# A change to a kernel

A Trainium2 kernel in raw Bass for eight cores. Each change is traced through the code before it is run; then its result is given, and at the end why.

## The inputs

The reference program's inputs, by name, type and shape, before any split over the cores:

~~~text
x: float32 [16, 128, 256]
ctx_2048: float32 [16, 128, 256]
mask_1x1x2048x2048_if1: int32 [1, 1, 256, 256]
mask_BxS2_bk0: bool [16, 128]
L0_attn_slope_rate: float32 [16, 1, 1]
L0_attn_w_qkv: float32 [6144, 256]
L0_attn_w_gate: float32 [2048, 256]
L0_attn_w_out: float32 [256, 2048]
L0_attn_norm_w: float32 [2048]
L0_xattn_wq: float32 [128, 128]
L0_xattn_bq: float32 [128]
L0_xattn_wk: float32 [128, 128]
L0_xattn_bk: float32 [128]
L0_xattn_wv: float32 [128, 128]
L0_xattn_bv: float32 [128]
L0_xattn_wo: float32 [128, 128]
L0_xattn_bo: float32 [128]
L0_ffn_gate_w: float32 [8, 256]
L0_ffn_shared_wg: float32 [352, 256]
L0_ffn_shared_wu: float32 [352, 256]
L0_ffn_shared_wd: float32 [256, 352]
L0_ffn_exp_wg: float32 [8, 176, 256]
L0_ffn_exp_wu: float32 [8, 176, 256]
L0_ffn_exp_wd: float32 [8, 256, 176]
L1_attn_Wq: float32 [256, 2048]
L1_attn_Wk: float32 [256, 1024]
L1_attn_Wv: float32 [256, 1024]
L1_attn_Wg: float32 [256, 8]
L1_attn_Wc: float32 [2048, 256]
L1_attn_bc: float32 [256]
L1_xattn_wq: float32 [256, 2048]
L1_xattn_wk: float32 [256, 512]
L1_xattn_wv: float32 [256, 512]
L1_xattn_wo: float32 [2048, 256]
L1_xattn_wk_ctx: float32 [256, 512]
L1_xattn_wv_ctx: float32 [256, 512]
L1_xattn_q_norm_w: float32 [128]
L1_xattn_k_norm_w: float32 [128]
L1_ffn_W_router: float32 [256, 8]
L1_ffn_W_gate: float32 [256, 688]
L1_ffn_W_up: float32 [256, 688]
L1_ffn_W_down: float32 [688, 256]
L1_ffn_sA_gate: float32 [256, 8]
L1_ffn_sB_gate: float32 [8, 688]
L1_ffn_sA_up: float32 [256, 8]
L1_ffn_sB_up: float32 [8, 688]
L1_ffn_sA_down: float32 [688, 8]
L1_ffn_sB_down: float32 [8, 256]
L1_ffn_A_gate: float32 [8, 256, 8]
L1_ffn_B_gate: float32 [8, 8, 688]
L1_ffn_A_up: float32 [8, 256, 8]
L1_ffn_B_up: float32 [8, 8, 688]
L1_ffn_A_down: float32 [8, 688, 8]
L1_ffn_B_down: float32 [8, 8, 256]
L1_ffn_expert_bias: float32 [8]
L2_attn_Wq: float32 [256, 32, 64]
L2_attn_bq: float32 [32, 64]
L2_attn_Wk: float32 [256, 8, 64]
L2_attn_bk: float32 [8, 64]
L2_attn_Wv: float32 [256, 8, 64]
L2_attn_bv: float32 [8, 64]
L2_attn_Wo: float32 [32, 64, 256]
L2_attn_bo: float32 [256]
L2_attn_sinks: float32 [32]
L2_ffn_A: float32 [8, 64, 256]
L2_ffn_Bw: float32 [8, 256, 64]
L2_ffn_Wg: float32 [8, 256]
L3_attn_Ws: float32 [256, 32]
L3_attn_Wa: float32 [256, 32]
L3_attn_Wo: float32 [256, 256]
L3_attn_bo: float32 [256]
L3_ffn_gate_w: float32 [16, 256]
L3_ffn_w1: float32 [16, 352, 256]
L3_ffn_w2: float32 [16, 256, 176]
L3_ffn_shared_w1: float32 [704, 256]
L3_ffn_shared_w2: float32 [256, 352]
~~~

## The kernel

This version passes the check below. Parts that the changes do not touch are left out, as marked.

~~~python
from contextlib import ExitStack
import concourse.bass as bass
import numpy as np
from concourse import mybir
F32 = mybir.dt.float32
F32R = mybir.dt.float32r
I32 = mybir.dt.int32
U8 = mybir.dt.uint8
ALU = mybir.AluOpType
ACT = mybir.ActivationFunctionType
AX = mybir.AxisListType.X
P = 128
B = 2
D = 256
KD = D // P
N = B * P
# ... lines 17 to 34 left out
class Core:
    def __init__(self, nc, ctx, dram):
# ... lines 37 to 42 left out
        self.bank = [ctx.enter_context(nc.psum_tensor(f"bank{i}", [P, 512], F32)) for i in range(8)]
# ... lines 44 to 46 left out
        self.half = self.sb("half_sb", [P, 4])
# ... lines 48 to 53 left out
        self.x_added, self.stats_done, self.mv_done, self.eps_done, self.rstd_done = (
            own("x_added"), own("norm_stats_done"), own("norm_mv_done"), own("norm_eps_done"), own("norm_rstd_done"))
# ... lines 56 to 59 left out
        self.weights_loaded = {n[2:]: own(f"weights_loaded_{n[2:]}") for n in dram if n.startswith("w_") and n != "w_L0a"}
        self.first_loaded = own("weights_loaded_L0a_first")
        self.pair_loaded = [own(f"weights_loaded_L0a_pair{r}") for r in range(HEAD_PAIRS)]
        self.ident = self.constant("ident")
        self.memory_mask = self.arena[:, MASK_AT:MASK_AT + B * P // 4]
    def sb(self, name, shape, dt=F32, ctx=None):
        return (ctx or self.ctx).enter_context(self.nc.sbuf_tensor(name, shape, dt))
    def sem(self, name):
        self.sems_used += 1
        return self.shared_sems[self.sems_used - 1]
# ... lines 70 to 74 left out
    def x_step(self, b):
        return self.x_added if b < B - 1 else self.sublayer_done
    def constant(self, name):
        lo, hi = CONST_AT[name]
        return self.const[:, lo:hi]
# ... lines 80 to 104 left out
        def carve(*shape):
            size = int(np.prod(shape))
            a = area[:, taken[0]:taken[0] + size]
            taken[0] += size
            assert taken[0] <= hi, (taken[0], hi)
            if len(shape) == 2:
                return a.rearrange("p (a b) -> p a b", a=shape[0])
            if len(shape) == 3:
                return a.rearrange("p (a b c) -> p a b c", a=shape[0], b=shape[1])
            return a
# ... lines 115 to 123 left out
HEAD_PAIRS = 8
# ... lines 125 to 128 left out
    for _ in range(count):
        core.nc.tensor.matmul(bank[:, D:D + P], core.ident, core.ident, start=True, stop=True)
def norm_of(core, n, b):
    at = core.norm_sb[:, n % 2, b, :]
# ... lines 133 to 152 left out
        stats, mv, _ = norm_of(core, n, b)
# ... lines 154 to 165 left out
    stats, mv, _ = norm_of(core, n, B - 1)
    core.nc.vector.bn_aggr(mv, stats).then_inc(core.mv_done, 1)
    for b in range(B):
        _, mv, rstd = norm_of(core, n, b)
# ... lines 170 to 174 left out
    _, _, rstd = norm_of(core, n, b)
    pool.wait_ge(core.eps_done, B * n + b + 1)
    core.nc.gpsimd.tensor_tensor(rstd, rstd, core.half[:, 0:1], ALU.pow).then_inc(core.rstd_done, 1)
def normalise(core, s, tokens=None, before_low=None):
# ... lines 179 to 213 left out
def norm_state(core, name, carve, turn_to_features=True, exact_carve=None):
# ... lines 215 to 223 left out
        self.nc, self.weights, self.width = core.nc, weights, weights.shape[1] // KD
# ... lines 225 to 247 left out
    def __init__(self, core, name, chunks, routed, gated, slots, low_slots, exact_carve, low_carve=None, select_carve=None):
        self.core, self.nc, self.name = core, core.nc, name
# ... lines 250 to 264 left out
        sem = lambda n: core.sem(f"{name}_{n}")
# ... lines 266 to 298 left out
    sem = lambda name: core.sem(f"L0a_{name}")
    carve, exact_carve = core.work("L0a"), core.exact_work()
# ... lines 301 to 305 left out
    qT, kT, gate, ow, sq, z = (carve(2, N) for _ in range(6))
# ... lines 307 to 309 left out
    q_bank, k_bank, _, g_bank, s_bank, o_bank = core.bank_n[0:6]
    v_bank, y_bank = core.bank[2][:, :], core.bank[6][:, :]
# ... lines 312 to 322 left out
    qT_done, kT_done, v_done, gate_done = sem("qT_done"), sem("kT_done"), sem("v_done"), sem("gate_done")
# ... lines 324 to 373 left out
        for step in range(H + 2):
# ... lines 375 to 470 left out
        for step in range(H + 1):
# ... lines 472 to 540 left out
def channel_cross_attention(core):
# ... lines 542 to 544 left out
    SM, PT = 6, 12
# ... lines 546 to 549 left out
    SCALE = 1.0 / float(np.sqrt(np.float32(C)))
    w = core.weights("L0x")
    block = core.sublayer()
    sem = lambda name: core.sem(f"L0x_{name}")
    carve = core.work("L0x")
# ... lines 555 to 563 left out
    sm, probs, pT = carve(SM, 2 * D), carve(SM, 2 * D), carve(PT, 2 * D)
    biased, sin_part = pT, sm
# ... lines 566 to 569 left out
    peak_neg = carve(SM, 2)
    total_inv, oT = carve(2, D), carve(2, D)
    bank = core.bank
    t_bank, o_bank, s_bank = bank[0:2], bank[2:4], bank[4:8]
# ... lines 574 to 579 left out
    cos_done, sin_done, roped = sem("cos_done"), sem("sin_done"), sem("roped")
    v_made, v_done = sem("v_made"), sem("v_done")
# ... lines 582 to 584 left out
    scores_made, masked, peak_done = sem("scores_made"), sem("masked"), sem("peak_done")
    exp_done, p_turned, pT_done, o_made = sem("exp_done"), sem("p_turned"), sem("pT_done"), sem("o_made")
    inverted, oT_done, y_made = sem("inverted"), sem("oT_done"), sem("y_made")
    n_vector, _, _ = normalise(core, s, tokens=q_all)
    both = lambda a: a.rearrange("p b d -> p (b d)")
# ... lines 590 to 660 left out
        for step in range(made_at(SEQS - 1) + 6):
# ... lines 662 to 734 left out
        for step in range(UNITS + PT_LAG):
# ... lines 736 to 768 left out
        cos = core.constant("cos0").unsqueeze(1).to_broadcast([P, 2, D])
        sin = core.constant("sin0").unsqueeze(1).to_broadcast([P, 2, D])
        pair = lambda a: a.rearrange("p (b d) -> p b d", b=2)
# ... lines 772 to 783 left out
        bv = w["bv"].unsqueeze(1).to_broadcast([P, 4, P])
# ... lines 785 to 799 left out
            nc.vector.scalar_tensor_tensor(out=xb, in0=o_bank[i][:, 0:D], scalar=w["bo"], in1=xb,
                                           op0=ALU.add, op1=ALU.add).then_inc(core.x_step(i), 1)
            begin_norm(core, s["n"] + 1, dve, i)
        for step in range(made_at(SEQS - 1) + 8):
# ... lines 804 to 825 left out
def router(core, name, E, top, kind, s, gate_split, carve, exact_carve, bias=None, scale=1.0, floor=0.0, ones=0):
    nc = core.nc
    R, KEPT = E + ones, E + 8 - top
# ... lines 829 to 832 left out
    listed, best, total = carve(B, KEPT), carve(B, 8), carve(B)
    share_parts, shareT = exact_carve(B, P), exact_carve(N)
    assert kind == "sigmoid" or scale == 2.0 ** round(np.log2(scale))
    sem = lambda n: core.sem(f"{name}_{n}")
# ... lines 837 to 920 left out
    sem = lambda n: core.sem(f"{name}_{n}")
    carve = core.work(name)
# ... lines 923 to 930 left out
    g_bank, u_bank, c_bank, y_bank = core.bank_n[0:2], core.bank_n[2:4], core.bank_n[4:6], core.bank[6]
# ... lines 932 to 999 left out
        for step in range(chunks + LAG):
# ... lines 1001 to 1024 left out
        for step in range(chunks + 1):
# ... lines 1026 to 1078 left out
    sem = lambda n: core.sem(f"L2f_{n}")
    carve, exact_carve = core.work("L2f"), core.exact_work(2 * CH * W + 2 * KD * 8 + CH * P)
# ... lines 1081 to 1087 left out
    g_bank, y_bank = core.bank_n[0:CH], core.bank[6]
# ... lines 1089 to 1157 left out
        for _ in r_vector(dve):
# ... lines 1159 to 1177 left out
def power_attention(core):
    nc, HQ, HK, OFFSET, EPS = core.nc, 16, 8, 6.906768, 1e-6
    SCALE = 1.0 / 128 ** 0.5
# ... lines 1181 to 1187 left out
    sem = lambda n: core.sem(f"L1a_{n}")
    carve, exact_carve = core.work("L1a"), core.exact_work()
# ... lines 1190 to 1195 left out
    qT, kT, a, decay = (carve(2, N) for _ in range(4))
# ... lines 1197 to 1200 left out
    q_bank, k_bank, w_bank, s_bank = core.bank_n[0], core.bank_n[1], core.bank[1][:, N:2 * N], core.bank_n[3]
    on_bank, y_bank, v_bank = core.bank[4:6], (core.bank[2][:, :], core.bank[6][:, :]), core.bank[7][:, :]
# ... lines 1203 to 1212 left out
    k_made, v_made, q_made, kT_done, v_done, qT_done = (
        sem("k_made"), sem("v_made"), sem("q_made"), sem("kT_done"), sem("v_done"), sem("qT_done"))
# ... lines 1215 to 1218 left out
    zh_done, zl_done, y_made, x_step = sem("zh_done"), sem("zl_done"), sem("y_made"), sem("x_step")
# ... lines 1220 to 1240 left out
        for step in range(HQ + 2):
# ... lines 1242 to 1263 left out
        for step in range(HQ + 4):
# ... lines 1265 to 1359 left out
        nc.scalar.activation(soft, soft, ACT.Ln, bias=1.0).then_inc(soft_done, 1)
        round_v(0)
        for step in range(HQ + 2):
# ... lines 1363 to 1439 left out
        for step in range(HQ + 4):
# ... lines 1441 to 1480 left out
def rotary_cross_attention(core):
    nc, EPS, HD = core.nc, 1e-6, 128
    w = core.weights("L1x")
    proj = {n: w[n].rearrange("p (k n) -> p k n", k=KD) for n in ("q", "k", "v", "kc", "vc")}
    wo = w["o"].rearrange("p (h n) -> p h n", h=16)
    KINDS = ["k", "kc", "q0", "v", "vc", "q1", "q2", "q3"]
    NP, NU = 2 * len(KINDS), 16
    ROPES = [n for n in range(NP) if KINDS[n % 8][0] != "v"]
    VALUES = [n for n in range(NP) if KINDS[n % 8][0] == "v"]
    NR, NV = len(ROPES), len(VALUES)
    LEAD, LAG_T, LAG_O, LAG_Y, LAG_X = 8, 2, 3, 4, 3
    STEPS = LEAD + NU + LAG_Y
# ... lines 1493 to 1496 left out
    sem = lambda n: core.sem(f"L1x_{n}")
    carve = core.work("L1x")
    s = norm_state(core, "L1x", carve)
    xcur = core.xnT.rearrange("p k b t -> p k (b t)")
    ccur = core.ctxT.rearrange("p k b t -> p k (b t)")
    raw, cos_part, sin_part, turned_in = carve(2, 512), carve(2, 512), carve(2, 512), carve(2, 512)
    square = carve(512)
    sums = carve(2, 24)
    qT, kT, v = carve(2, 16, P), carve(2, 4, 2 * P), carve(2, 2, 512)
    sm, probs, pT, oT = s["xn"].rearrange("p (a b) d -> p a (b d)", a=2), carve(2, 512), carve(2, 512), carve(2, 256)
    peak, peak_neg, total = carve(2, 2), carve(2, 2), carve(2, 2)
# ... lines 1508 to 1510 left out
    p_bank, x_bank, s_bank, t_bank, o_bank, y_bank = (
# ... lines 1512 to 1514 left out
    piece_made, raw_done, square_done, sums_done, factor_done = (
        sem("piece_made"), sem("raw_done"), sem("square_done"), sem("sums_done"), sem("factor_done"))
    reduced, parts_done, roped, rope_turned, rope_done, v_done = (
        sem("reduced"), sem("parts_done"), sem("roped"), sem("rope_turned"), sem("rope_done"), sem("v_done"))
    added = sem("pool_added")
    scores_made, masked, peak_done, exp_done, total_inv, p_done = (
        sem("scores_made"), sem("masked"), sem("peak_done"), sem("exp_done"), sem("total_inv"), sem("p_done"))
    p_turned, pT_done, o_made, oT_done, y_made = (
        sem("p_turned"), sem("pT_done"), sem("o_made"), sem("oT_done"), sem("y_made"))
# ... lines 1524 to 1530 left out
    def _(pool):
        nc.gpsimd.memset(minus_one, -1.0)
        for step in range(LEAD + NU):
            if step in ROPES:
                r, i, kind, n = ROPES.index(step), step // 8, KINDS[step % 8], step
# ... lines 1536 to 1564 left out
    def _(pe):
# ... lines 1566 to 1570 left out
        for step in range(STEPS):
            if step < NP:
                n, i, kind = step, step // 8, KINDS[step % 8]
                src = ccur if kind[-1] == "c" else xcur
# ... lines 1575 to 1611 left out
            if LEAD + LAG_O <= step < LEAD + LAG_O + NU:
# ... lines 1613 to 1618 left out
                for hh in range(2):
                    for c in range(2):
                        kv = m // 2
# ... lines 1622 to 1636 left out
    def _(act):
        context_features(core, None, act, ctx_turned, ctxT_done, core.bank[2:4])
        n_scalar(act)
        for step in range(LEAD + NU + LAG_O):
            if step in ROPES:
                n, r = step, ROPES.index(step)
                act.wait_ge(piece_made, n + 1)
                if r >= 2:
                    act.wait_ge(parts_done, r - 1)
                nc.scalar.copy(raw[:, r % 2, :], p_bank[n % 2][:, :]).then_inc(raw_done, 1)
# ... lines 1647 to 1649 left out
                nc.scalar.activation(square, raw[:, r % 2, :], ACT.Square).then_inc(square_done, 1)
            if step in VALUES:
                n, i = step, step // 8
                act.wait_ge(piece_made, n + 1)
                nc.scalar.copy(v[:, i, 0 if KINDS[n % 8] == "vc" else 1, :], p_bank[n % 2][:, :]).then_inc(v_done, 1)
            if LEAD + LAG_T <= step < LEAD + LAG_T + NU:
                u = step - LEAD - LAG_T
                act.wait_ge(p_turned, u + 1)
                nc.scalar.copy(pT[:, u % 2, :], t_bank[:, :]).then_inc(pT_done, 1)
            if LEAD <= step < LEAD + NU:
                u = step - LEAD
                i, m = u // 8, u % 8
                act.wait_ge(peak_done, u + 1)
                if u >= 2:
                    act.wait_ge(p_turned, u - 1)
                for hh in range(2):
                    h = 2 * m + hh
                    last = nc.scalar.activation(probs[:, u % 2, hh * 256:(hh + 1) * 256], sm[:, u % 2, hh * 256:(hh + 1) * 256],
                                                ACT.Exp, bias=peak_neg[:, u % 2, hh:hh + 1],
                                                scale=sums[:, i, 8 + h:9 + h], accum_out=total[:, u % 2, hh:hh + 1])
                last.then_inc(exp_done, 1)
            if LEAD + LAG_O <= step:
                u = step - LEAD - LAG_O
                act.wait_ge(o_made, u + 1)
                nc.scalar.copy(oT[:, u % 2, :], o_bank[:, 0:256]).then_inc(oT_done, 1)
    @block.vector
    def _(dve):
        n_vector(dve)
        dve.wait_ge(core.weights_loaded["L1x"], 16)
        cos, sin = core.constant("cos1"), core.constant("sin1")
# ... lines 1680 to 1686 left out
        nc.vector.tensor_copy(visible[:, 1, :], core.constant("causal_bias")).then_inc(tables_done, 1)
        dve.wait_ge(tables_done, 1)
        def add_to_x(i):
            dve.wait_ge(y_made, i + 1)
            xb = core.x[:, i, :]
            nc.vector.tensor_tensor(xb, y_bank[i][:, 0:D], xb, ALU.add).then_inc(core.x_step(i), 1)
            begin_norm(core, s["n"] + 1, dve, i)
        for step in range(LEAD + NU):
            if step - LAG_X in ROPES:
                n = step - LAG_X
                r, i, kind = ROPES.index(n), n // 8, KINDS[n % 8]
                dve.wait_ge(rope_turned, r + 1)
# ... lines 1699 to 1703 left out
                nc.vector.tensor_copy(out, heads(x_bank[:, :])).then_inc(rope_done, 1)
            if LEAD <= step:
# ... lines 1706 to 1708 left out
                if u >= 2:
                    dve.wait_ge(exp_done, u - 1)
                dve.wait_ge(factor_done, ready[(i, f"q{m // 2}")])
                for hh in range(2):
                    last = nc.vector.tensor_tensor_reduce(
                        out=sm[:, u % 2, hh * 256:(hh + 1) * 256], in0=s_bank[:, hh * 256:(hh + 1) * 256],
                        in1=visible.rearrange("p a b -> p (a b)"), scale=1.0, scalar=-3e38, op0=ALU.add, op1=ALU.max,
                        accum_out=peak[:, u % 2, hh:hh + 1])
                last.then_inc(masked, 1)
                dve.wait_ge(masked, u + 1)
                nc.vector.scalar_tensor_tensor(out=peak_neg[:, u % 2, :], in0=peak[:, u % 2, :], scalar=-1.0,
                                               in1=sums[:, i, 8 + 2 * m:10 + 2 * m], op0=ALU.mult,
                                               op1=ALU.mult).then_inc(peak_done, 1)
            if step in ROPES:
                r, i, kind = ROPES.index(step), step // 8, KINDS[step % 8]
# ... lines 1724 to 1727 left out
                if r >= 2:
                    dve.wait_ge(roped, r - 1)
                part, src = heads(cos_part[:, r % 2, :]), heads(raw[:, r % 2, :])
                if kind == "kc":
                    last = nc.vector.tensor_tensor(part, src, over(w["kn"]), ALU.mult)
                else:
# ... lines 1734 to 1736 left out
                    last = nc.vector.tensor_tensor(part[:, :, 64:128], src[:, :, 0:64], over(sw[:, 64:128]), ALU.mult)
                last.then_inc(parts_done, 1)
                dve.wait_ge(square_done, r + 1)
                nc.vector.tensor_reduce(into, heads(square), AX, ALU.add).then_inc(reduced, 1)
                dve.wait_ge(reduced, r + 1)
                if kind[0] == "k":
                    nc.vector.tensor_scalar(into, into, 1.0 / HD, EPS, ALU.mult, ALU.add).then_inc(sums_done, 1)
                else:
                    nc.vector.tensor_scalar(into, into, HD * EPS, None, ALU.add).then_inc(sums_done, 1)
            if step == LEAD + 8 + LAG_Y:
# ... lines 1747 to 1786 stand in the diff
    fours = lambda a: a.rearrange("p (m d) -> p m d", m=4)
    @block.sync
    def _(sp):
        sp.dma_start(core.memory_mask.bitcast(U8), core.dram["memory_mask"].to_broadcast([P, B * P])).then_inc(core.mask_loaded, 16)
        for what in LOADS["L2a"]:
            core.load(sp, what)
# ... lines 1793 to 1848 stand in the diff
                pe.wait_ge(p_done, u + 1)
                if u:
                    pe.wait_ge(pT_done, u)
                for e in range(2):
                    for m in range(4):
                        last = nc.tensor.transpose(t_bank[e][:, m * P:(m + 1) * P],
                                                   sm[:, u % SM, e, m * P:(m + 1) * P], core.ident)
# ... lines 1856 to 1884 stand in the diff
                u = SLOT.index(step) - LAG_T
                act.wait_ge(p_turned, u + 1)
                if u:
                    act.wait_ge(o_made, u)
# ... lines 1889 to 1905 stand in the diff
                nc.scalar.copy(oT[:, u % 2, :], o_bank[:, :]).then_inc(oT_done, 1)
        for i in range(AHEAD):
            expert.round(act, i)
    @block.vector
# ... lines 1910 to 1981 stand in the diff
        for i in range(AHEAD):
            expert.rest(dve, nc.vector, i)
        add_to_x(1)
def lora_experts(core):
    nc, CH, R = core.nc, 6, 72
    w = core.weights("L1f")
    IN, DOWN = 2 * KD * P, D + R
    W, SLOTS, ROUTES = IN + DOWN, 4, 9
    chunk_w = w["chunks"].rearrange("p (c f) -> p c f", c=CH)
    block = core.sublayer()
    sem = lambda n: core.sem(f"L1f_{n}")
# ... lines 1993 to 2005 left out
    g_bank, u_bank, y_bank = core.bank_n[0:2], core.bank_n[2:4], core.bank[6]
# ... lines 2007 to 2019 left out
    def _(pool):
        def rest(c):
            pool.wait_ge(wh_done, c + 1)
            nc.gpsimd.tensor_tensor(exact(wl[:, c % SLOTS, :]), chunk_w[:, c, :], wh[:, c % SLOTS, :], ALU.subtract).then_inc(wl_done, 1)
        rest(0)
        pool.wait_ge(ah_done, 1)
        nc.gpsimd.tensor_tensor(exact(al), w["a_in"], ah, ALU.subtract).then_inc(al_done, 1)
# ... lines 2027 to 2149 left out
def token_attention(core, name):
    nc = core.nc
    own = name == "L3a"
    SCALE = 1.0 / float(np.sqrt(32)) if own else 1.0 / 16
# ... lines 2154 to 2158 left out
    sm, pT = carve(B, P), carve(B, P)
    peak, total = carve(B), carve(B)
    s_bank, v_bank, t_bank, y_bank = core.bank[0:2], core.bank[2:4], core.bank[4:6], core.bank[6:8]
# ... lines 2162 to 2171 left out
    sa_made, sa_done, v_made, v_done = sem("sa_made"), sem("sa_done"), sem("v_made"), sem("v_done")
    scores_made, masked, peak_done, peak_negated, exp_done = (
        sem("scores_made"), sem("masked"), sem("peak_done"), sem("peak_negated"), sem("exp_done"))
    inverted, p_done, p_turned, pT_done, y_made, b_added = (
# ... lines 2176 to 2220 left out
    def _(act):
# ... lines 2222 to 2229 left out
        for b in range(B):
            act.wait_ge(peak_negated, b + 1)
            nc.scalar.activation(sm[:, b, :], sm[:, b, :], ACT.Exp, bias=peak[:, b:b + 1], scale=SCALE,
                                 accum_out=total[:, b:b + 1]).then_inc(exp_done, 1)
# ... lines 2234 to 2240 left out
    def _(dve):
# ... lines 2242 to 2279 left out
        for b in range(B):
# ... lines 2281 to 2283 left out
            nc.vector.tensor_tensor(core.x[:, b, :], y_bank[b][:, 0:D], core.x[:, b, :], ALU.add).then_inc(core.x_step(b), 1)
# ... lines 2285 to 2289 left out
def column_cross_attention(core):
    nc = core.nc
    SCALE = 1.0 / 16
# ... lines 2293 to 2297 left out
    sm = carve(B, 2 * D)
    peak, total = carve(B, 2), carve(B, 2)
    s_bank, y_bank = core.bank[2:4], core.bank[4:6]
    scores_made, peak_done, peak_negated, exp_done = sem("scores_made"), sem("peak_done"), sem("peak_negated"), sem("exp_done")
    inverted, p_done, y_made = sem("inverted"), sem("p_done"), sem("y_made")
    n_vector, _, _ = normalise(core, s, tokens=xn)
    expert = core.expert_weights["L3f"]
    halves = lambda a: a.rearrange("p (h d) -> p h d", h=2)
# ... lines 2306 to 2310 left out
    def _(pe):
# ... lines 2312 to 2318 left out
        for b in range(B):
            pe.wait_ge(p_done, b + 1)
# ... lines 2321 to 2325 left out
    def _(act):
        expert.round_select(act)
        for b in range(B):
            act.wait_ge(peak_negated, b + 1)
            for half in range(2):
                part = slice(half * D, (half + 1) * D)
                last = nc.scalar.activation(sm[:, b, part], s_bank[b][:, part], ACT.Exp, bias=peak[:, b, half:half + 1],
                                            scale=SCALE, accum_out=total[:, b, half:half + 1])
            last.then_inc(exp_done, 1)
# ... lines 2335 to 2337 left out
    def _(dve):
        n_vector(dve)
        for b in range(B):
            dve.wait_ge(scores_made, b + 1)
            nc.vector.tensor_reduce(peak[:, b, :], halves(s_bank[b][:, :]), AX, ALU.max).then_inc(peak_done, 1)
            dve.wait_ge(peak_done, b + 1)
            nc.vector.tensor_scalar(peak[:, b, :], peak[:, b, :], -SCALE, None, ALU.mult).then_inc(peak_negated, 1)
        for b in range(B):
            dve.wait_ge(exp_done, b + 1)
            nc.vector.reciprocal(total[:, b, :], total[:, b, :]).then_inc(inverted, 1)
# ... lines 2348 to 2351 left out
            last.then_inc(p_done, 1)
        for b in range(B):
            dve.wait_ge(y_made, b + 1)
            nc.vector.tensor_tensor(core.x[:, b, :], y_bank[b][:, 0:D], core.x[:, b, :], ALU.add).then_inc(core.x_step(b), 1)
# ... lines 2356 to 2365 left out
def constants():
    i = np.arange(P)
    s, t = i[:, None], i[None, :]
    def rope(half, base, dim):
        return np.outer(i.astype(np.float32),
                        (1.0 / np.float32(base) ** (np.arange(0, dim, 2, dtype=np.float32) / dim)).astype(np.float32)[:half])
    parts = {
# ... lines 2373 to 2376 left out
    c, pos = i % 8, np.arange(D, dtype=np.float32)
    theta = (1.0 / np.float32(10000.0) ** (np.arange(0, 4, 2, dtype=np.float32) / 4)).astype(np.float32)
    angle = pos[None, :] * theta[c % 2][:, None]
    parts["cos0"] = np.where(c[:, None] < 4, np.cos(angle), 1.0)
    parts["sin0"] = np.where(c[:, None] < 4, np.sin(angle), 0.0)
    turn = np.zeros((P, P))
    for p in range(P):
        if p % 8 < 2:
            turn[p + 2, p] = -1.0
        elif p % 8 < 4:
            turn[p - 2, p] = 1.0
# ... lines 2388 to 2395 stand in the diff
        at_col += a.shape[1]
    return np.ascontiguousarray(np.concatenate([a.astype(np.float32) for a in parts.values()], 1))
def rows(w):
    w = np.asarray(w)
    k = -(-w.shape[0] // P)
    w = np.concatenate([w, np.zeros((k * P - w.shape[0], w.shape[1]), w.dtype)]) if k * P > w.shape[0] else w
    return w.reshape(k, P, -1).transpose(1, 0, 2).reshape(P, -1)
def on_top(w):
    w = np.asarray(w)
    return np.concatenate([w, np.zeros((P - w.shape[0], w.shape[1]), w.dtype)])
# ... lines 2406 to 2410 left out
def spread(v):
    v = np.asarray(v).reshape(1, -1)
    return np.broadcast_to(v, (P, v.shape[1]))
# ... lines 2414 to 2427 left out
def arrays_of(i):
    T = np.transpose
# ... lines 2430 to 2433 left out
    qkv = rows(T(i["L0_attn_w_qkv"])).reshape(P, KD, HEAD_PAIRS, 2, 3, P)
# ... lines 2435 to 2450 left out
    def chunked(inputs, back):
        parts = [w.transpose(0, 2, 1, 3).reshape(P, w.shape[2], -1) for w in inputs]
# ... lines 2453 to 2466 left out
    out["w_L2f"] = pack("L2f", {
        "router": rows(T(i["L2_ffn_Wg"])),
        "chunks": chunked([rows(T(i["L2_ffn_A"].reshape(-1, D))).reshape(P, KD, -1, P)],
                          rows(i["L2_ffn_Bw"].transpose(0, 2, 1).reshape(-1, D)).reshape(P, -1, D)),
        "select": twice(selector(8, 4 * P, 64))})
    wq, wk, wv = (rows(i["L1_attn_" + n]) for n in ("Wq", "Wk", "Wv"))
    qk = np.concatenate([wq.reshape(P, KD, 8, 2, P), wk.reshape(P, KD, 8, 1, P)], 3).transpose(0, 2, 3, 1, 4).reshape(P, -1)
    out["w_L1a"] = pack("L1a", {
        "qk": qk, "v": wv.reshape(P, KD, 4, 2 * P).transpose(0, 2, 1, 3).reshape(P, -1), "g": rows(i["L1_attn_Wg"]),
        "c": rows(i["L1_attn_Wc"]), "bc": spread(i["L1_attn_bc"])})
# ... lines 2477 to 2495 stand in the diff
    g = {n[7:]: v for n, v in i.items() if n.startswith("L1_ffn_")}
    hid = lambda a: rows(wide(a, f)).reshape(P, KD, 6, P)
    out["w_L1f"] = pack("L1f", {
        "router": rows(g["W_router"]), "bias": spread(g["expert_bias"]),
        "chunks": chunked([hid(g["W_gate"]), hid(g["W_up"])],
                          np.concatenate([rows(g["W_down"]).reshape(P, 6, -1), rows(rank(g["A_down"], g["sA_down"])).reshape(P, 6, -1)], 2)),
        "a_in": np.concatenate([rows(rank(g["A_gate"], g["sA_gate"])), rows(rank(g["A_up"], g["sA_up"]))], 1),
        "b_gate": on_top(wide(back(g["B_gate"], g["sB_gate"]), f)), "b_up": on_top(wide(back(g["B_up"], g["sB_up"]), f)),
        "b_down": on_top(back(g["B_down"], g["sB_down"])), "select": twice(selector(9, 72, 8))})
    both = np.concatenate([rows(i[f"L3_attn_W{n}"]).reshape(P, KD, 32) for n in "sa"], 2).reshape(P, -1)
# ... lines 2506 to 2508 left out
CORES = 8
# ... lines 2510 to 2560 left out
def kernel(**inputs):
# ... lines 2562 to 2572 left out
    parts = [r.results[c]["out_x"].reshape(P, B, D).transpose(1, 0, 2) for c in range(CORES)]
    return np.concatenate(parts, 0)
~~~

## The check

Each version is built for the chip and then run in the instruction-level simulator with its race detector on. The run must end, and the outputs must be finite and agree with the reference within bounds. A version can fail by a data race, a semaphore race, a deadlock, NaN or inf, wrong values, a read of memory that it has not written, or a refusal by the build. The simulator fills memory that was never written with NaN and refuses most reads of bytes that still belong to an earlier tile. The race detector takes semaphore waits and drains, with what follows from them, as order. Queue order serves between TensorE's matmuls and transposes, except in the row-tile case below; on another engine it does not order a compute instruction's write after an earlier compute instruction's read, whatever the distance. It also counts as data races, when nothing orders them, two engines on one PSUM bank and 32-partition quadrant, reads included; two matmuls from different row tiles of one tiling mode into one bank and quadrant; and two Pool instructions in which different Q7 cores both read or both write the same 16 partitions, the cores being counted from each operand's start partition. A wait on an engine's compute instruction covers its earlier compute instructions. Most reads of SBUF or PSUM bytes last written under another tensor's name are refused, padding included.

## Change 1, to the kernel above

~~~diff
--- before.py
+++ after.py
@@ -1747,40 +1747,39 @@
                 add_to_x(0)
         add_to_x(1)
 def sink_attention(core):
-    nc, HD = core.nc, 64
+    nc, HD, QUAD = core.nc, 64, 32
     w = core.weights("L2a")
-    proj = {n: w[n].rearrange("p (k n) -> p k n", k=KD) for n in "qkv"}
+    wq = w["q"].rearrange("p (k t n) -> p k t n", k=KD, n=D)
+    wk = w["k"].rearrange("p (k t n) -> p k t n", k=KD, n=D)
+    wv = w["v"].rearrange("p (k n) -> p k n", k=KD)
     wo = w["o"].rearrange("p (m n) -> p m n", m=16)
-    KINDS = ["k", "v", "q0", "q1", "q2", "q3"]
-    NK = len(KINDS)
-    NP, NU = 2 * NK, 8
-    ROPES = [n for n in range(NP) if KINDS[n % NK] != "v"]
-    NR = len(ROPES)
-    LAG_X = 3
-    SLOT = [6, 7, 9, 10, 12, 13, 14, 15, 16, 17, 18, 19]
+    PIECES = ["k0", "q0", "q1", "v0", "v1", "q2", "q3", "k1", "q4", "q5", "q6", "q7"]
+    NP, NU = len(PIECES), 8
+    TURNED = [p for p in PIECES if p[0] != "v"]
+    SLOT = [4, 5, 8, 9, 11, 12, 13, 14, 15, 16, 17, 18]
     LAG_T, LAG_O, LAG_Y = 2, 3, 4
-    STEPS = 20
+    STEPS = SLOT[-1] + 1
     SM = 3
+    unit = lambda u: (u % 2, u // 4, u // 2 % 2)
     block = core.sublayer()
     sem = lambda n: core.sem(f"L2a_{n}")
     carve = core.work("L2a")
     s = norm_state(core, "L2a", carve)
     xcur = core.xnT.rearrange("p k b t -> p k (b t)")
-    raw, cos_part, sin_part, turned_in = (carve(2, 512) for _ in range(4))
-    qT, kT, v = carve(2, 16, P), carve(2, 4, P), carve(2, 512)
+    even_part, odd_part = carve(2, 512), carve(2, 512)
+    qT, kT, v = carve(8, 2, N), carve(2, 2, N), carve(2, 512)
     sm, pT, oT = carve(SM, 2, 512), carve(2, 512), carve(2, 512)
-    peak, sinks, sink_part, total = carve(2, 8), carve(32), carve(2, 8), carve(2, 8)
-    p_bank, x_bank, s_bank, t_bank, o_bank, y_bank = (
-        core.bank[0], core.bank[1], core.bank[2:4], core.bank[4:6], core.bank[6], core.bank[7])
-    piece_bank = lambda n: t_bank[1] if n % 2 == 1 and n < SLOT[LAG_T] else p_bank
+    peak, peak_neg, sinks_neg, sink_part, total = carve(2, 8), carve(2, 8), carve(32), carve(2, 8), carve(2, 8)
+    first_exp = carve(8)
+    piece_bank, s_bank, t_bank, o_bank, y_bank = core.bank[0:2], core.bank[2:4], core.bank[4:6], core.bank[6], core.bank[7]
     expert = core.expert_weights["L2f"] = ExpertWeights(core, "L2f", 4, 4, False, 4, 4, core.exact_work())
     core.mask_loaded = sem("mask_loaded")
     sinks_done = sem("sinks_done")
-    piece_made, piece_done, parts_done, roped = sem("piece_made"), sem("piece_done"), sem("parts_done"), sem("roped")
-    rope_turned, rope_done = sem("rope_turned"), sem("rope_done")
+    piece_made, v_done, parts_done, roped = sem("piece_made"), sem("v_done"), sem("parts_done"), sem("roped")
+    half_made = sem("half_made")
     scores_made, peaks, peak_done, moved = sem("scores_made"), sem("peaks"), sem("peak_done"), sem("moved")
-    exp_done, summed, total_done, total_inv, p_done = (
-        sem("exp_done"), sem("summed"), sem("total_done"), sem("total_inv"), sem("p_done"))
+    heads_done, exp_done, sink_done, summed, total_done, total_inv, p_done = (
+        sem("heads_done"), sem("exp_done"), sem("sink_done"), sem("summed"), sem("total_done"), sem("total_inv"), sem("p_done"))
     p_turned, pT_done, o_made, oT_done, y_made, bias_added = (
         sem("p_turned"), sem("pT_done"), sem("o_made"), sem("oT_done"), sem("y_made"), sem("bias_added"))
     n_vector, n_tensor, n_scalar = normalise(core, s)
@@ -1793,56 +1792,66 @@
     @block.gpsimd
     def _(pool):
         for step in range(STEPS):
-            if step in ROPES:
-                r = ROPES.index(step)
+            if step < NP and PIECES[step][0] != "v":
+                piece = PIECES[step]
+                r = TURNED.index(piece)
                 pool.wait_ge(parts_done, r + 1)
-                if r >= 2:
-                    pool.wait_ge(rope_turned, r - 1)
-                nc.gpsimd.tensor_tensor(turned_in[:, r % 2, :], cos_part[:, r % 2, :], sin_part[:, r % 2, :],
+                out = (qT if piece[0] == "q" else kT)[:, int(piece[1]), :, :]
+                nc.gpsimd.tensor_tensor(out.rearrange("p e n -> p (e n)"), even_part[:, r % 2, :], odd_part[:, r % 2, :],
                                         ALU.add).then_inc(roped, 1)
-            if step in SLOT[:NU]:
-                u = SLOT.index(step)
+            if step in SLOT[1:NU + 1]:
+                u = SLOT.index(step) - 1
                 pool.wait_ge(total_inv, u + 1)
                 p8 = sm[:, u % SM, :, :].rearrange("p e (m d) -> p (e m) d", m=4)
                 nc.gpsimd.tensor_tensor(p8, p8, total[:, u % 2, :].unsqueeze(2).to_broadcast([P, 8, P]),
                                         ALU.mult).then_inc(p_done, 1)
     @block.tensor
     def _(pe):
+        def bank_read(n):
+            if PIECES[n][0] == "v":
+                pe.wait_ge(v_done, int(PIECES[n][1]) + 1)
+            else:
+                pe.wait_ge(parts_done, TURNED.index(PIECES[n]) + 1)
         n_tensor(pe)
         pe.wait_ge(s["features_done"], B)
         pe.wait_ge(core.weights_loaded["L2a"], 16)
         for step in range(STEPS):
             if step < NP:
-                n, i, kind = step, step // NK, KINDS[step % NK]
-                rhs = proj["q"][:, :, 512 * int(kind[1]):512 * int(kind[1]) + 512] if kind[0] == "q" else proj[kind]
-                if n >= SLOT[LAG_T]:
-                    pe.wait_ge(piece_done, n)
-                elif n >= 2:
-                    pe.wait_ge(piece_done, n - 1)
-                for k in range(KD):
-                    last = nc.tensor.matmul(piece_bank(n)[:, :], xcur[:, k, i * P:(i + 1) * P], rhs[:, k, :],
-                                            start=(k == 0), stop=(k == KD - 1))
+                n, kind, t = step, PIECES[step][0], int(PIECES[step][1])
+                bank = piece_bank[n % 2]
+                if n >= 2:
+                    bank_read(n - 2)
+                if kind == "v":
+                    for k in range(KD):
+                        last = nc.tensor.matmul(bank[:, :], xcur[:, k, t * P:(t + 1) * P], wv[:, k, :],
+                                                start=(k == 0), stop=(k == KD - 1))
+                else:
+                    weights = (wq if kind == "q" else wk)[:, :, t, :]
+                    for e in range(2):
+                        for k in range(KD):
+                            last = nc.tensor.matmul(bank[:, e * N:(e + 1) * N], weights[:, k, e * P:(e + 1) * P], xcur[:, k, :],
+                                                    start=(k == 0), stop=(k == KD - 1))
                 last.then_inc(piece_made, 1)
-            if step - LAG_X in ROPES:
-                r = ROPES.index(step - LAG_X)
-                pe.wait_ge(roped, r + 1)
-                if r:
-                    pe.wait_ge(rope_done, r)
-                for h in range(4):
-                    last = nc.tensor.transpose(x_bank[:, h * P:(h + 1) * P],
-                                               turned_in[:, r % 2, h * P:(h + 1) * P], core.ident)
-                last.then_inc(rope_turned, 1)
             if step in SLOT[:NU]:
                 u = SLOT.index(step)
-                i, a = u // 4, u % 4
-                pe.wait_ge(rope_done, ROPES.index(NK * i + 2 + a) + 1)
+                i, g, half = unit(u)
+                pe.wait_ge(roped, TURNED.index(f"q{4 * g + 2 * half + 1}") + 1)
                 if u:
+                    pe.wait_ge(heads_done, u)
                     pe.wait_ge(moved, u)
-                for m in range(4):
+                for pair in range(2):
+                    if pair:
+                        pe.wait_ge(half_made, u + 1)
                     for e in range(2):
-                        last = nc.tensor.matmul(s_bank[e][:, m * P:(m + 1) * P],
-                                                qT[e * HD:(e + 1) * HD, i, 4 * a + m, :],
-                                                kT[e * HD:(e + 1) * HD, i, a, :], start=True, stop=True)
+                        for m in range(2):
+                            for j in (2 * pair, 2 * pair + 1):
+                                lanes, slot = slice(QUAD * j, QUAD * (j + 1)), 2 * pair + m
+                                last = nc.tensor.matmul(s_bank[j % 2][:, slot * P:(slot + 1) * P],
+                                                        qT[lanes, 4 * g + 2 * half + m, e, i * P:(i + 1) * P],
+                                                        kT[lanes, g, e, i * P:(i + 1) * P],
+                                                        start=(pair == 0 and e == 0 and m == 0), stop=(e == 1), skip_group_check=True)
+                    if pair == 0:
+                        last.then_inc(half_made, 1)
                 last.then_inc(scores_made, 1)
             if step in SLOT[LAG_T:LAG_T + NU]:
                 u = SLOT.index(step) - LAG_T
@@ -1856,29 +1865,31 @@
                 last.then_inc(p_turned, 1)
             if step in SLOT[LAG_O:LAG_O + NU]:
                 u = SLOT.index(step) - LAG_O
-                i, a = u // 4, u % 4
+                i, g, _ = unit(u)
                 pe.wait_ge(pT_done, u + 1)
+                pe.wait_ge(v_done, i + 1)
                 if u:
                     pe.wait_ge(oT_done, u)
-                for e in range(2):
-                    kv = 2 * a + e
-                    last = nc.tensor.matmul(o_bank[e * HD:(e + 1) * HD, :], v[:, i, kv * HD:(kv + 1) * HD],
-                                            pT[:, e, :], start=True, stop=True)
+                for j in range(4):
+                    kv, e, two = 4 * g + j, j % 2, slice(j // 2 * N, (j // 2 + 1) * N)
+                    last = nc.tensor.matmul(o_bank[e * HD:(e + 1) * HD, two], v[:, i, kv * HD:(kv + 1) * HD], pT[:, e, two],
+                                            start=True, stop=True)
                 last.then_inc(o_made, 1)
             if step in SLOT[LAG_Y:]:
                 u = SLOT.index(step) - LAG_Y
-                i, a = u // 4, u % 4
+                i, g, half = unit(u)
                 pe.wait_ge(oT_done, u + 1)
-                if a == 0 and i:
-                    pe.wait_ge(core.x_added, s["n"] + 1)
-                for m in range(4):
-                    last = nc.tensor.matmul(y_bank[:, 0:D], oT[:, u % 2, m * P:(m + 1) * P], wo[:, 4 * a + m, :],
-                                            start=(a == 0 and m == 0), stop=(a == 3 and m == 3))
-                if a == 3:
+                for c in range(4):
+                    last = nc.tensor.matmul(y_bank[:, i * D:(i + 1) * D], oT[:, u % 2, c * P:(c + 1) * P],
+                                            wo[:, 4 * (2 * g + c // 2) + 2 * half + c % 2, :],
+                                            start=(u == 0 and c == 0), stop=(u >= NU - 2 and c == 3), skip_group_check=True)
+                if u >= NU - 2:
                     last.then_inc(y_made, 1)
     @block.scalar
     def _(act):
         n_scalar(act)
+        act.wait_ge(core.weights_loaded["L2a"], 16)
+        nc.scalar.activation(first_exp, w["sinks"][:, 0:8], ACT.Exp)
         expert.round_select(act)
         for step in range(STEPS):
             if step in SLOT[LAG_T:LAG_T + NU]:
@@ -1889,17 +1900,21 @@
                 for e in range(2):
                     last = nc.scalar.copy(pT[:, e, :], t_bank[e][:, :])
                 last.then_inc(pT_done, 1)
-            if step - LAG_X in ROPES:
-                n = step - LAG_X
-                r, i, kind = ROPES.index(n), n // NK, KINDS[n % NK]
-                act.wait_ge(rope_turned, r + 1)
-                out = qT[:, i, 4 * int(kind[1]):4 * int(kind[1]) + 4, :] if kind[0] == "q" else kT[:, i, :, :]
-                nc.scalar.copy(out, fours(x_bank[:, :])).then_inc(rope_done, 1)
             if step in SLOT[:NU]:
                 u = SLOT.index(step)
+                act.wait_ge(peak_done, u + 1)
+                if u >= SM:
+                    act.wait_ge(p_turned, u - SM + 1)
+                if u >= 2:
+                    act.wait_ge(p_done, u - 1)
+                for m in range(4):
+                    last = nc.scalar.activation(sm[:, u % SM, 0, m * P:(m + 1) * P], s_bank[0][:, m * P:(m + 1) * P], ACT.Exp,
+                                                bias=peak_neg[:, u % 2, m:m + 1], scale=0.125,
+                                                accum_out=total[:, u % 2, m:m + 1])
+                last.then_inc(heads_done, 1)
                 act.wait_ge(moved, u + 1)
-                nc.scalar.activation(sink_part[:, u % 2, :], sink_part[:, u % 2, :], ACT.Exp, scale=0.125)
-                nc.scalar.activation(sm[:, u % SM, :, :], sm[:, u % SM, :, :], ACT.Exp, scale=0.125).then_inc(exp_done, 1)
+                nc.scalar.activation(sm[:, u % SM, 1, :], sm[:, u % SM, 1, :], ACT.Exp).then_inc(exp_done, 1)
+                nc.scalar.activation(sink_part[:, u % 2, :], sink_part[:, u % 2, :], ACT.Exp).then_inc(sink_done, 1)
             if step in SLOT[LAG_O:LAG_O + NU]:
                 u = SLOT.index(step) - LAG_O
                 act.wait_ge(o_made, u + 1)
@@ -1910,72 +1925,68 @@
     def _(dve):
         n_vector(dve)
         dve.wait_ge(core.weights_loaded["L2a"], 16)
-        nc.vector.tensor_scalar(sinks, w["sinks"], 8.0, None, ALU.mult).then_inc(sinks_done, 1)
+        nc.vector.tensor_scalar(sinks_neg, w["sinks"], -1.0, None, ALU.mult).then_inc(sinks_done, 1)
         dve.wait_ge(sinks_done, 1)
-        eights = lambda a: a.rearrange("p (h d) -> p h d", h=8)
+        sin_cos, cos_sin = w["rope"][:, 0:2 * N], w["rope"][:, N:3 * N]
+        twice_bank = lambda a: a.unsqueeze(1).to_broadcast([P, 2, N])
+        halves = lambda a: a.rearrange("p (e n) -> p e n", e=2)
         def add_to_x(i):
             dve.wait_ge(y_made, i + 1)
             xb = core.x[:, i, :]
             dve.wait_ge(bias_added, 1)
-            nc.vector.tensor_tensor(xb, y_bank[:, 0:D], xb, ALU.add).then_inc(core.x_step(i), 1)
+            nc.vector.tensor_tensor(xb, y_bank[:, i * D:(i + 1) * D], xb, ALU.add).then_inc(core.x_step(i), 1)
             begin_norm(core, s["n"] + 1, dve, i)
         def invert_total(u):
             dve.wait_ge(exp_done, u + 1)
-            nc.vector.tensor_reduce(total[:, u % 2, :], sm[:, u % SM, :, :].rearrange("p e (m d) -> p (e m) d", m=4),
-                                    AX, ALU.add).then_inc(summed, 1)
+            nc.vector.tensor_reduce(total[:, u % 2, 4:8], fours(sm[:, u % SM, 1, :]), AX, ALU.add).then_inc(summed, 1)
             dve.wait_ge(summed, u + 1)
+            dve.wait_ge(heads_done, u + 1)
+            dve.wait_ge(sink_done, u + 1)
             nc.vector.tensor_tensor(total[:, u % 2, :], total[:, u % 2, :], sink_part[:, u % 2, :],
                                     ALU.add).then_inc(total_done, 1)
             dve.wait_ge(total_done, u + 1)
             nc.vector.reciprocal(total[:, u % 2, :], total[:, u % 2, :]).then_inc(total_inv, 1)
         for step in range(STEPS):
             if step < NP:
-                n, i, kind = step, step // NK, KINDS[step % NK]
+                n, kind, t = step, PIECES[step][0], int(PIECES[step][1])
+                bank = piece_bank[n % 2]
                 dve.wait_ge(piece_made, n + 1)
                 if kind == "v":
-                    nc.vector.tensor_tensor(v[:, i, :], piece_bank(n)[:, :], w["bv"], ALU.add).then_inc(piece_done, 1)
+                    nc.vector.tensor_tensor(v[:, t, :], bank[:, :], w["bv"], ALU.add).then_inc(v_done, 1)
                 else:
-                    r = ROPES.index(n)
-                    bias = w["bk"] if kind == "k" else w["bq"][:, 512 * int(kind[1]):512 * int(kind[1]) + 512]
-                    nc.vector.tensor_tensor(raw[:, r % 2, :], piece_bank(n)[:, :], bias, ALU.add).then_inc(piece_done, 1)
-                    dve.wait_ge(piece_done, n + 1)
+                    r = TURNED.index(PIECES[n])
+                    at = 2 * (t if kind == "q" else 8 + t)
                     if r >= 2:
                         dve.wait_ge(roped, r - 1)
-                    cos = core.constant("cos2").unsqueeze(1)
-                    sin = core.constant("sin2").unsqueeze(1)
-                    halves = raw[:, r % 2, :].rearrange("p (a d) -> p a d", a=16)
-                    nc.vector.tensor_tensor(cos_part[:, r % 2, :].rearrange("p (a d) -> p a d", a=16), halves,
-                                            cos.to_broadcast([P, 16, 32]), ALU.mult)
-                    out, src = eights(sin_part[:, r % 2, :]), eights(raw[:, r % 2, :])
-                    nc.vector.scalar_tensor_tensor(out=out[:, :, 0:32], in0=src[:, :, 32:64], scalar=-1.0,
-                                                   in1=sin.to_broadcast([P, 8, 32]), op0=ALU.mult, op1=ALU.mult)
-                    nc.vector.tensor_tensor(out[:, :, 32:64], src[:, :, 0:32], sin.to_broadcast([P, 8, 32]),
-                                            ALU.mult).then_inc(parts_done, 1)
+                    nc.vector.scalar_tensor_tensor(out=halves(even_part[:, r % 2, :]), in0=twice_bank(bank[:, 0:N]),
+                                                   scalar=w["bqk"][:, at:at + 1], in1=halves(cos_sin),
+                                                   op0=ALU.add, op1=ALU.mult)
+                    nc.vector.scalar_tensor_tensor(out=halves(odd_part[:, r % 2, :]), in0=twice_bank(bank[:, N:2 * N]),
+                                                   scalar=w["bqk"][:, at + 1:at + 2], in1=halves(sin_cos),
+                                                   op0=ALU.add, op1=ALU.mult).then_inc(parts_done, 1)
             if step in SLOT[1:NU + 1]:
                 invert_total(SLOT.index(step) - 1)
             if step in SLOT[:NU]:
                 u = SLOT.index(step)
-                a = u % 4
                 dve.wait_ge(scores_made, u + 1)
                 for e in range(2):
                     last = nc.vector.tensor_reduce(peak[:, u % 2, 4 * e:4 * e + 4], fours(s_bank[e][:, :]), AX, ALU.max)
                 last.then_inc(peaks, 1)
                 dve.wait_ge(peaks, u + 1)
-                sink = sinks[:, 8 * a:8 * a + 8]
-                nc.vector.tensor_tensor(peak[:, u % 2, :], peak[:, u % 2, :], sink, ALU.max).then_inc(peak_done, 1)
+                eight = slice(8 * (u // 2), 8 * (u // 2) + 8)
+                nc.vector.scalar_tensor_tensor(out=peak_neg[:, u % 2, :], in0=peak[:, u % 2, :], scalar=-0.125,
+                                               in1=sinks_neg[:, eight], op0=ALU.mult, op1=ALU.min).then_inc(peak_done, 1)
                 dve.wait_ge(peak_done, u + 1)
                 if u >= SM:
                     dve.wait_ge(p_turned, u - SM + 1)
-                nc.vector.tensor_tensor(sink_part[:, u % 2, :], sink, peak[:, u % 2, :], ALU.subtract)
-                for e in range(2):
-                    last = nc.vector.tensor_tensor(fours(sm[:, u % SM, e, :]), fours(s_bank[e][:, :]),
-                                                   peak[:, u % 2, 4 * e:4 * e + 4].unsqueeze(2).to_broadcast([P, 4, P]),
-                                                   ALU.subtract)
-                last.then_inc(moved, 1)
+                nc.vector.tensor_tensor(sink_part[:, u % 2, :], peak_neg[:, u % 2, :], w["sinks"][:, eight], ALU.add)
+                nc.vector.scalar_tensor_tensor(out=fours(sm[:, u % SM, 1, :]), in0=fours(s_bank[1][:, :]), scalar=0.125,
+                                               in1=peak_neg[:, u % 2, 4:8].unsqueeze(2).to_broadcast([P, 4, P]),
+                                               op0=ALU.mult, op1=ALU.add).then_inc(moved, 1)
             if step == SLOT[3]:
                 dve.wait_ge(s["xn_done"], B)
                 nc.vector.tensor_tensor(core.x[:, :, :], core.x[:, :, :], w["bo"].unsqueeze(1).to_broadcast([P, B, D]), ALU.add).then_inc(bias_added, 1)
-            if step == SLOT[3 + LAG_Y]:
+            if step == STEPS - 1:
                 add_to_x(0)
         dve.wait_ge(core.weights_loaded["L2f"], 16)
         expert.gate.split(dve)
@@ -2388,8 +2399,6 @@
     parts["turn0"] = turn
     f1 = rope(64, 10000.0, 128)
     parts["cos1"], parts["sin1"] = np.cos(f1), np.sin(f1)
-    f2 = i[:, None].astype(np.float32) * (1.0 / np.float32(150000.0) ** (np.arange(32, dtype=np.float32) * 2.0 / 64)).astype(np.float32)
-    parts["cos2"], parts["sin2"] = np.cos(f2), np.sin(f2)
     at_col = 0
     for name, a in parts.items():
         CONST_AT[name] = (at_col, at_col + a.shape[1])
@@ -2477,19 +2486,22 @@
     out["w_L1x"] = pack("L1x", {
         **{n: rows(i["L1_xattn_" + m]) for n, m in (("q", "wq"), ("k", "wk"), ("v", "wv"), ("kc", "wk_ctx"), ("vc", "wv_ctx"), ("o", "wo"))},
         "qn": spread(i["L1_xattn_q_norm_w"]), "kn": spread(i["L1_xattn_k_norm_w"])})
-    def paired(q):
-        q = q.reshape(*q.shape[:-2], 4, 2, 4, 64)
-        q = np.swapaxes(q, -3, -2)
-        return evens_first(q).reshape(*q.shape[:-4], 2048)
-    def evens_first(q):
-        q = q.reshape(*q.shape[:-1], 32, 2)
-        return np.swapaxes(q, -1, -2).reshape(*q.shape[:-2], 64)
-    kvs = lambda k: evens_first(k).reshape(*k.shape[:-2], 512)
+    def by_pairs(q):
+        q = q.reshape(-1, 2, 4, 4, 32, 2)
+        return q.transpose(0, 1, 3, 5, 2, 4).reshape(q.shape[0], 2048)
+    keys = lambda k: k.reshape(-1, 2, 4, 32, 2).transpose(0, 1, 4, 2, 3).reshape(-1, 512)
+    of_lanes = lambda a: a.reshape(-1, P).T
+    angle = np.arange(P, dtype=np.float32)[:, None] * (
+        1.0 / np.float32(150000.0) ** (np.arange(32, dtype=np.float32) * 2.0 / 64)).astype(np.float32)
+    lanes = lambda a: np.tile(a.T.astype(np.float32), (4, B))
     o = i["L2_attn_Wo"].reshape(4, 2, 4, 64, D).transpose(0, 2, 1, 3, 4).reshape(2048, D)
     out["w_L2a"] = pack("L2a", {
-        "q": rows(paired(i["L2_attn_Wq"])), "k": rows(kvs(i["L2_attn_Wk"])), "v": rows(i["L2_attn_Wv"].reshape(D, 512)),
-        "o": rows(o), "bq": spread(paired(i["L2_attn_bq"])), "bk": spread(kvs(i["L2_attn_bk"])),
-        "bv": spread(i["L2_attn_bv"]), "bo": spread(i["L2_attn_bo"]), "sinks": spread(i["L2_attn_sinks"])})
+        "q": rows(by_pairs(i["L2_attn_Wq"].reshape(D, -1))), "k": rows(keys(i["L2_attn_Wk"].reshape(D, -1))),
+        "v": rows(i["L2_attn_Wv"].reshape(D, 512)), "o": rows(o),
+        "bqk": np.concatenate([of_lanes(by_pairs(i["L2_attn_bq"].reshape(1, -1))), of_lanes(keys(i["L2_attn_bk"].reshape(1, -1)))], 1),
+        "rope": np.concatenate([lanes(-np.sin(angle)), lanes(np.cos(angle)), lanes(np.sin(angle))], 1),
+        "bv": spread(i["L2_attn_bv"]), "bo": spread(i["L2_attn_bo"]),
+        "sinks": spread(i["L2_attn_sinks"].reshape(2, 2, 2, 2, 2).transpose(0, 3, 2, 1, 4))})
     f = 6 * P
     rank = lambda a, sh: np.concatenate([a.transpose(1, 0, 2).reshape(a.shape[1], -1), sh], 1)
     back = lambda b, sh: np.concatenate([b.reshape(-1, b.shape[2]), sh], 0)
~~~

### Trace

1. The hunks in order.
   - Setup: `PIECES`, `SLOT`, `STEPS = 19`, `unit(u) = (u % 2, u // 4, u // 2 % 2)`. New tiles are `even_part`, `odd_part`, `peak_neg`, `sinks_neg`, `first_exp`. `piece_bank` is banks 0 and 1, `s_bank` 2 and 3, `t_bank` 4 and 5, `o_bank` 6, `y_bank` 7. New semaphores are `v_done`, `half_made`, `heads_done`, `sink_done`.
   - Pool: one rope add straight into `qT`/`kT`; the multiply by `total` moves to `SLOT[1:NU + 1]`.
   - TensorE: the q and k pieces are made already transposed, scores come from four 32-lane row tiles in two halves, `o` is made in four matmuls, and `y` goes into two halves of one bank. The `x_added` wait goes away.
   - ScalarE: `first_exp`; Exp directly from `s_bank[0]` with `accum_out`.
   - VectorE: rope parts from PSUM, negated peaks, `add_to_x(0)` at `STEPS - 1`.
   - Host: `cos2`/`sin2` go away; weights are repacked and `bqk` and `rope` added.

2. Piece banks. Piece n goes to bank n % 2. At n = 2 the queue runs `bank_read(0)`, which is `parts_done >= 1`. At n = 5 it waits for piece 3, "v0", with `v_done >= 1`. At n = 11 it waits for piece 9, "q5", at TURNED index 7, so `parts_done >= 8`. The increment sits on the second VectorE read of the bank, so both reads are covered. The bank is free when it is rewritten.

3. Rope outputs. `even_part[:, r % 2]` is rewritten after `dve.wait_ge(roped, r - 1)`, which is the Pool add of r − 2. Scores u = 0 wait for `q1`, TURNED index 2, so `roped >= 3`, which also covers k0. Scores u = 4 wait for `q5`, index 7, after k1 at index 5. Every `qT` and `kT` byte read has been written.

4. Do row tiles share a score bank while in flight? Pair 0 uses j = 0 and 1, on lanes 0–31 and 32–63, into `s_bank[0]` and `s_bank[1]`. Pair 1 uses j = 2 and 3 into the same two banks from other row tiles. The Trainium skill's PSUM page states that two row tiles of one mode writing one bank collide. Here `pe.wait_ge(half_made, u + 1)` stands between them, and the increment is on the last matmul of pair 0. From unit to unit, `heads_done` and `moved` follow `scores_made`, which orders pair 1 of u before pair 0 of u + 1.

5. Accumulation flags in `s_bank`. At e = 0, m = 0, j = 0 and j = 1 each carry `start`, one per bank. This clears that bank's written bits over all four quadrants. Slot 1 and, in pair 1, slots 2 and 3 then find clear bits and overwrite; e = 1 adds. The sums are right.

6. Readers of `s_bank`. VectorE reduces both banks, then signals `peaks` and `peak_done`. ScalarE reads bank 0 only after `peak_done >= u + 1`, while VectorE then reads bank 1 only. The two engines hold different banks, so no collision arises here.

7. Two-slot tiles. ScalarE writes `total[:, u % 2, m]` after `p_done >= u - 1`, the Pool read of unit u − 2. VectorE rewrites `peak_neg` and `sink_part` after `invert_total(u - 1)`, which waited `heads_done >= u` and `sink_done >= u`. The reuse of `sm` by both ScalarE and VectorE waits `p_turned >= u - 2` for u ≥ 3. The sums in `total[.., 4:8]` and the accumulated 0:4 are both waited for before the sink is added.

8. Could the waits form a cycle? At u = 2 (step 8), VectorE first runs `invert_total(1)`, which needs ScalarE's unit 1 from step 5. Pool multiplies unit 1 at step 8. TensorE issues scores 2 first, then the transposes of unit 0, whose Pool multiply stood at step 5. ScalarE copies unit 0 before the Exp of unit 2. Each wait points at work already earlier on its queue. At the end, `o` of u = 7 at step 17 needs transposes of step 16. There is no cycle.

9. The sinks order. `transpose(0, 3, 2, 1, 4)` yields (g, half, e, pair, m). The column index is 8 * (u // 2) + 4e + 2·pair + m, matching the slots of `s_bank[e]`.

10. `o_bank`. The column halves e = 0 and 1 go to partitions 0–63 and 64–127; j = 2 and 3 take columns 256–511 with their own `start`. Clearing bits leaves earlier data intact, and each region takes a single matmul. The copy by ScalarE waits `o_made`, and the next unit waits `oT_done`.

11. `y_bank` as an accumulator. u = 0 starts the bank; u = 1 (i = 1) finds clear bits in columns 256–511 and overwrites; later units add. The arithmetic is right. The increments are `if u >= NU - 2: last.then_inc(y_made, 1)`, so u = 6 (i = 0) makes the count 1 and u = 7 (i = 1) makes it 2.

12. Is the bank still being written when VectorE reads it? TensorE at step 17 does `o` of u = 7, then `y` of u = 6, giving `y_made` = 1. At step 18 it waits only `oT_done >= 8`, then writes `y_bank[:, 256:512]` for u = 7 on all 128 partitions. VectorE's `add_to_x(0)` at step 18 waits `y_made >= 1` and `bias_added >= 1`, then reads `y_bank[:, 0:256]`. These are different columns of bank 7, in the same four quadrants.

13. Does another wait order the pair? VectorE's last earlier waits are those of `invert_total(7)` at step 14 and `add_to_x`'s own; none comes from `y` of u = 7. In the other direction, `oT_done >= 8` comes from ScalarE's copy after `o_made >= 8`, and neither depends on the add. The old guard `pe.wait_ge(core.x_added, s["n"] + 1)` was removed. The old bank also had i = 1 waiting for the add of i = 0; here the columns are disjoint, but the skill's PSUM page says that a different address in the same bank and quadrant still collides. The accesses are unordered.

14. Remaining places. The `bias_added` addition precedes both adds. New operands have at most one PSUM tensor input per VectorE instruction. The bodies of `normalise` and the carve budget are left out, so space is not judged.

15. The values, the slots and the waits trace correctly except at bank 7. There the VectorE read for i = 0 and the TensorE writes for u = 7 have no order either way. The forecast is a PSUM bank race reported by the detector, at the end of the sublayer.

Verdict before the run: it fails with a data race (chance of passing: 5 in 100).

### Result

The version failed with a data race.

~~~text
PsumBankConflict: PSUM bank conflict (core 0): DVE READ(bank7) and the earlier PE WRITE(bank7) both use PSUM bank 7, partitions 0-31, and nothing orders them: the earlier instruction is PE instruction #2414 and engine DVE is only synchronized with PE instructions through #2410.
Prior Instruction I-6603 :  PE Matmult out=[dt.float32@bank7_set+256:[[512, 128], [1, 256]]] in=[dt.float32@arena_set+13584:[[37167, 128], [1, 256]], dt.float32@arena_set+31408:[[37167, 128], [1, 128]]] start_tensor_calc=False stop_tensor_calc=True tile_size=(128, 128) tile_position=(0, 0)  update:S[shared31]++1
Current Instruction I-8126 : DVE TensorTensor wait:S[shared32]>=1 out=[dt.float32@x_tokens_set:[[512, 128], [1, 256]]] in=[dt.float32@bank7_set:[[512, 128], [1, 256]], dt.float32@x_tokens_set:[[512, 128], [1, 256]]] op=AluOpType.add  update:S[x_added]++1
~~~

## Trying a fix

Steps 12 and 13 found this: I-6603 is the u = 7 write at `bank7_set+256`, I-8126 the add for i = 0 waiting `S[shared32]>=1`, synchronized through #2410, not #2414. Both adds must wait for the bank's last writer; `y_made` at `B` supplies that.

~~~diff
--- before.py
+++ after.py
@@ -1932,5 +1932,5 @@
         halves = lambda a: a.rearrange("p (e n) -> p e n", e=2)
         def add_to_x(i):
-            dve.wait_ge(y_made, i + 1)
+            dve.wait_ge(y_made, B)
             xb = core.x[:, i, :]
             dve.wait_ge(bias_added, 1)
~~~

`y_made` gets two increments, from u = 6 and u = 7, so `B` = 2 is reached once all writes to `y_bank` are complete. No deadlock should follow: VectorE has finished its part of unit 7 by step 16, and the u = 7 projection waits only for `oT_done`. The remaining risk is a fault hidden later, in value order or in left-out lines of the next sublayer; the traced waits make it small. Chance of passing: 88 in 100.

The patched version passed the check.

The run confirms that `y_made` at `B` orders both adds after the last write to `y_bank`; the patched version was not run on a chip. It cures the fault and gives up the overlap of the i = 0 add with unit 7's matmuls. "Both adds must wait" is false: a TensorE wait on `x_added` before unit 7's matmuls would also order the pair, and i = 1 already waited for 2.

## Why change 1 failed

The deciding rule is in the Trainium skill's PSUM page: two engines on one bank and 32-partition quadrant need an order, even at different columns. In the passing kernel `pe.wait_ge(core.x_added, s["n"] + 1)` protected the bank, holding i = 1's matmuls behind the add of i = 0. A chip would be harmed if the accesses overlap: the skill page reports a collision error and wrong read data.

The trace in hindsight. The forecast was right. Steps 12 and 13 decided it. One number is false: step 13 says "`invert_total(7)` at step 14", but `SLOT[1:NU + 1]` puts it at `SLOT[8]` = 15. The conclusion is untouched. Step 14 left the carve budget unjudged, because its lines are left out; the simulator run shows that the build accepted the space. The row-tile, `s_bank` flag and sinks-order steps (4, 5 and 9) are supported by the patched version, which keeps those lines, though only under the simulator. So are step 11's flags, one `start` for both halves of `y_bank`, because the patch leaves that matmul as it was.

To carry over. When two accumulators are packed into one PSUM bank and the wait between one's reader and the other's matmuls is removed, check order by bank and quadrant, not by column.
